# First CIN layer: field pairs formed from five shifted factors, four of them kept in SBUF, with alternating PSUM banks and a new select/keep/multiply schedule

A Trainium2 kernel in raw Bass, reviewed for correctness before it was run.

## The reference

~~~python
import numpy as np
import jax
import jax.numpy as jnp
def _softmax(x, axis=-1):
    return jax.nn.softmax(x, axis=axis)
def _gelu(x):
    return jax.nn.gelu(x, approximate=True)
def _silu(x):
    return jax.nn.silu(x)
def _sigmoid(x):
    return jax.nn.sigmoid(x)
def _layernorm(x, axis=-1, eps=1e-05):
    m = jnp.mean(x, axis=axis, keepdims=True)
    v = jnp.var(x, axis=axis, keepdims=True)
    return (x - m) / jnp.sqrt(v + eps)
def _scatter_add(tgt, idx, src, axis=0):
    return tgt.at[idx].add(src)
def _segment_sum(src, seg, n):
    return jax.ops.segment_sum(src, seg, n)
kernel_name = 'mk_dlrm_tower_d1_rec_r8_0f9653'
def setup_inputs(seed: int=0):
    np.random.seed(seed)
    _w = jnp.asarray
    def _rec_inputs():
        import jax
        import jax.numpy as jnp
        _tk = jax.random.key(seed)
        dense_ctx = jax.random.normal(jax.random.fold_in(_tk, 190), (2048, 16), jnp.float32)
        ids = jnp.stack([jax.random.randint(jax.random.fold_in(_tk, 200 + f), (2048,), 0, v, jnp.int32) for f, v in enumerate([125000, 12500, 1000, 12500, 12500, 125000, 125000, 1250, 1000, 125000, 1250, 12500, 12500, 125000, 1000, 12500, 1000, 125000, 1250, 12500, 1250, 12500, 1000, 1250, 1000, 12500, 125000, 1250, 1000, 12500, 125000, 125000, 1000, 1250, 1250, 12500, 1000, 12500, 125000])], axis=1)
        tbl_0 = 0.05 * jax.random.normal(jax.random.fold_in(_tk, 500 + 0), (125000, 16), jnp.float32)
        tbl_1 = 0.05 * jax.random.normal(jax.random.fold_in(_tk, 500 + 1), (12500, 16), jnp.float32)
        tbl_2 = 0.05 * jax.random.normal(jax.random.fold_in(_tk, 500 + 2), (1000, 16), jnp.float32)
        tbl_3 = 0.05 * jax.random.normal(jax.random.fold_in(_tk, 500 + 3), (12500, 16), jnp.float32)
        tbl_4 = 0.05 * jax.random.normal(jax.random.fold_in(_tk, 500 + 4), (12500, 16), jnp.float32)
        tbl_5 = 0.05 * jax.random.normal(jax.random.fold_in(_tk, 500 + 5), (125000, 16), jnp.float32)
        tbl_6 = 0.05 * jax.random.normal(jax.random.fold_in(_tk, 500 + 6), (125000, 16), jnp.float32)
        tbl_7 = 0.05 * jax.random.normal(jax.random.fold_in(_tk, 500 + 7), (1250, 16), jnp.float32)
        tbl_8 = 0.05 * jax.random.normal(jax.random.fold_in(_tk, 500 + 8), (1000, 16), jnp.float32)
        tbl_9 = 0.05 * jax.random.normal(jax.random.fold_in(_tk, 500 + 9), (125000, 16), jnp.float32)
        tbl_10 = 0.05 * jax.random.normal(jax.random.fold_in(_tk, 500 + 10), (1250, 16), jnp.float32)
        tbl_11 = 0.05 * jax.random.normal(jax.random.fold_in(_tk, 500 + 11), (12500, 16), jnp.float32)
        tbl_12 = 0.05 * jax.random.normal(jax.random.fold_in(_tk, 500 + 12), (12500, 16), jnp.float32)
        tbl_13 = 0.05 * jax.random.normal(jax.random.fold_in(_tk, 500 + 13), (125000, 16), jnp.float32)
        tbl_14 = 0.05 * jax.random.normal(jax.random.fold_in(_tk, 500 + 14), (1000, 16), jnp.float32)
        tbl_15 = 0.05 * jax.random.normal(jax.random.fold_in(_tk, 500 + 15), (12500, 16), jnp.float32)
        tbl_16 = 0.05 * jax.random.normal(jax.random.fold_in(_tk, 500 + 16), (1000, 16), jnp.float32)
        tbl_17 = 0.05 * jax.random.normal(jax.random.fold_in(_tk, 500 + 17), (125000, 16), jnp.float32)
        tbl_18 = 0.05 * jax.random.normal(jax.random.fold_in(_tk, 500 + 18), (1250, 16), jnp.float32)
        tbl_19 = 0.05 * jax.random.normal(jax.random.fold_in(_tk, 500 + 19), (12500, 16), jnp.float32)
        tbl_20 = 0.05 * jax.random.normal(jax.random.fold_in(_tk, 500 + 20), (1250, 16), jnp.float32)
        tbl_21 = 0.05 * jax.random.normal(jax.random.fold_in(_tk, 500 + 21), (12500, 16), jnp.float32)
        tbl_22 = 0.05 * jax.random.normal(jax.random.fold_in(_tk, 500 + 22), (1000, 16), jnp.float32)
        tbl_23 = 0.05 * jax.random.normal(jax.random.fold_in(_tk, 500 + 23), (1250, 16), jnp.float32)
        tbl_24 = 0.05 * jax.random.normal(jax.random.fold_in(_tk, 500 + 24), (1000, 16), jnp.float32)
        tbl_25 = 0.05 * jax.random.normal(jax.random.fold_in(_tk, 500 + 25), (12500, 16), jnp.float32)
        tbl_26 = 0.05 * jax.random.normal(jax.random.fold_in(_tk, 500 + 26), (125000, 16), jnp.float32)
        tbl_27 = 0.05 * jax.random.normal(jax.random.fold_in(_tk, 500 + 27), (1250, 16), jnp.float32)
        tbl_28 = 0.05 * jax.random.normal(jax.random.fold_in(_tk, 500 + 28), (1000, 16), jnp.float32)
        tbl_29 = 0.05 * jax.random.normal(jax.random.fold_in(_tk, 500 + 29), (12500, 16), jnp.float32)
        tbl_30 = 0.05 * jax.random.normal(jax.random.fold_in(_tk, 500 + 30), (125000, 16), jnp.float32)
        tbl_31 = 0.05 * jax.random.normal(jax.random.fold_in(_tk, 500 + 31), (125000, 16), jnp.float32)
        tbl_32 = 0.05 * jax.random.normal(jax.random.fold_in(_tk, 500 + 32), (1000, 16), jnp.float32)
        tbl_33 = 0.05 * jax.random.normal(jax.random.fold_in(_tk, 500 + 33), (1250, 16), jnp.float32)
        tbl_34 = 0.05 * jax.random.normal(jax.random.fold_in(_tk, 500 + 34), (1250, 16), jnp.float32)
        tbl_35 = 0.05 * jax.random.normal(jax.random.fold_in(_tk, 500 + 35), (12500, 16), jnp.float32)
        tbl_36 = 0.05 * jax.random.normal(jax.random.fold_in(_tk, 500 + 36), (1000, 16), jnp.float32)
        tbl_37 = 0.05 * jax.random.normal(jax.random.fold_in(_tk, 500 + 37), (12500, 16), jnp.float32)
        tbl_38 = 0.05 * jax.random.normal(jax.random.fold_in(_tk, 500 + 38), (125000, 16), jnp.float32)
        _rk = jax.random.fold_in(_tk, 7)
        W_top1 = 0.0606339 * jax.random.normal(jax.random.fold_in(_tk, 801), (272, 512), jnp.float32)
        W_top2 = 0.0441942 * jax.random.normal(jax.random.fold_in(_tk, 802), (512, 256), jnp.float32)
        W_top3 = 0.0625 * jax.random.normal(jax.random.fold_in(_tk, 803), (256, 1), jnp.float32)
        b_top1 = jnp.zeros((512,), jnp.float32)
        b_top2 = jnp.zeros((256,), jnp.float32)
        return (dense_ctx, ids, tbl_0, tbl_1, tbl_2, tbl_3, tbl_4, tbl_5, tbl_6, tbl_7, tbl_8, tbl_9, tbl_10, tbl_11, tbl_12, tbl_13, tbl_14, tbl_15, tbl_16, tbl_17, tbl_18, tbl_19, tbl_20, tbl_21, tbl_22, tbl_23, tbl_24, tbl_25, tbl_26, tbl_27, tbl_28, tbl_29, tbl_30, tbl_31, tbl_32, tbl_33, tbl_34, tbl_35, tbl_36, tbl_37, tbl_38, W_top1, b_top1, W_top2, b_top2, W_top3)
    dense_ctx, ids, tbl_0, tbl_1, tbl_2, tbl_3, tbl_4, tbl_5, tbl_6, tbl_7, tbl_8, tbl_9, tbl_10, tbl_11, tbl_12, tbl_13, tbl_14, tbl_15, tbl_16, tbl_17, tbl_18, tbl_19, tbl_20, tbl_21, tbl_22, tbl_23, tbl_24, tbl_25, tbl_26, tbl_27, tbl_28, tbl_29, tbl_30, tbl_31, tbl_32, tbl_33, tbl_34, tbl_35, tbl_36, tbl_37, tbl_38, W_top1, b_top1, W_top2, b_top2, W_top3 = _rec_inputs()
    def _L0_rec_setup():
        import jax, jax.numpy as jnp
        import numpy as np
        B, M, D = (1024, 39, 16)
        S1, S2 = (128, 128)
        def _cin_layer(x0, xk, W, b):
            out = jnp.einsum('bhd,bmd,shm->bsd', xk, x0, W) + b[None, :, None]
            return jax.nn.relu(out)
        key = jax.random.key(seed)
        k0, k1, k2 = jax.random.split(key, 3)
        x0 = jax.random.normal(k0, (B, M, D), dtype=jnp.float32)
        W1 = jax.random.normal(k1, (S1, M, M), dtype=jnp.float32) * 0.05
        b1 = jnp.zeros((S1,), dtype=jnp.float32)
        W2 = jax.random.normal(k2, (S2, S1, M), dtype=jnp.float32) * 0.05
        b2 = jnp.zeros((S2,), dtype=jnp.float32)
        return {'x0': x0, 'W1': W1, 'b1': b1, 'W2': W2, 'b2': b2}
    _L0_rec_all = _L0_rec_setup()
    _L0_rec_in = {k: v for k, v in _L0_rec_all.items() if k in ('W1', 'b1', 'W2', 'b2')}
    del _L0_rec_all
    return {'dense_ctx': dense_ctx, 'ids': ids, 'tbl_0': tbl_0, 'tbl_1': tbl_1, 'tbl_2': tbl_2, 'tbl_3': tbl_3, 'tbl_4': tbl_4, 'tbl_5': tbl_5, 'tbl_6': tbl_6, 'tbl_7': tbl_7, 'tbl_8': tbl_8, 'tbl_9': tbl_9, 'tbl_10': tbl_10, 'tbl_11': tbl_11, 'tbl_12': tbl_12, 'tbl_13': tbl_13, 'tbl_14': tbl_14, 'tbl_15': tbl_15, 'tbl_16': tbl_16, 'tbl_17': tbl_17, 'tbl_18': tbl_18, 'tbl_19': tbl_19, 'tbl_20': tbl_20, 'tbl_21': tbl_21, 'tbl_22': tbl_22, 'tbl_23': tbl_23, 'tbl_24': tbl_24, 'tbl_25': tbl_25, 'tbl_26': tbl_26, 'tbl_27': tbl_27, 'tbl_28': tbl_28, 'tbl_29': tbl_29, 'tbl_30': tbl_30, 'tbl_31': tbl_31, 'tbl_32': tbl_32, 'tbl_33': tbl_33, 'tbl_34': tbl_34, 'tbl_35': tbl_35, 'tbl_36': tbl_36, 'tbl_37': tbl_37, 'tbl_38': tbl_38, 'W_top1': W_top1, 'b_top1': b_top1, 'W_top2': W_top2, 'b_top2': b_top2, 'W_top3': W_top3, 'L0_rec_W1': _L0_rec_in['W1'], 'L0_rec_b1': _L0_rec_in['b1'], 'L0_rec_W2': _L0_rec_in['W2'], 'L0_rec_b2': _L0_rec_in['b2']}
def reference(dense_ctx, ids, tbl_0, tbl_1, tbl_2, tbl_3, tbl_4, tbl_5, tbl_6, tbl_7, tbl_8, tbl_9, tbl_10, tbl_11, tbl_12, tbl_13, tbl_14, tbl_15, tbl_16, tbl_17, tbl_18, tbl_19, tbl_20, tbl_21, tbl_22, tbl_23, tbl_24, tbl_25, tbl_26, tbl_27, tbl_28, tbl_29, tbl_30, tbl_31, tbl_32, tbl_33, tbl_34, tbl_35, tbl_36, tbl_37, tbl_38, W_top1, b_top1, W_top2, b_top2, W_top3, L0_rec_W1, L0_rec_b1, L0_rec_W2, L0_rec_b2):
    import jax
    import jax.numpy as jnp
    def _L0_rec_ref(x0, W1, b1, W2, b2):
        import jax, jax.numpy as jnp
        import numpy as np
        B, M, D = (1024, 39, 16)
        S1, S2 = (128, 128)
        def _cin_layer(x0, xk, W, b):
            out = jnp.einsum('bhd,bmd,shm->bsd', xk, x0, W) + b[None, :, None]
            return jax.nn.relu(out)
        x1 = _cin_layer(x0, x0, W1, b1)
        x2 = _cin_layer(x0, x1, W2, b2)
        p1 = x1.sum(axis=-1)
        p2 = x2.sum(axis=-1)
        return jnp.concatenate([p1, p2], axis=-1)
    e = jnp.stack([tbl_0[ids[:, 0]], tbl_1[ids[:, 1]], tbl_2[ids[:, 2]], tbl_3[ids[:, 3]], tbl_4[ids[:, 4]], tbl_5[ids[:, 5]], tbl_6[ids[:, 6]], tbl_7[ids[:, 7]], tbl_8[ids[:, 8]], tbl_9[ids[:, 9]], tbl_10[ids[:, 10]], tbl_11[ids[:, 11]], tbl_12[ids[:, 12]], tbl_13[ids[:, 13]], tbl_14[ids[:, 14]], tbl_15[ids[:, 15]], tbl_16[ids[:, 16]], tbl_17[ids[:, 17]], tbl_18[ids[:, 18]], tbl_19[ids[:, 19]], tbl_20[ids[:, 20]], tbl_21[ids[:, 21]], tbl_22[ids[:, 22]], tbl_23[ids[:, 23]], tbl_24[ids[:, 24]], tbl_25[ids[:, 25]], tbl_26[ids[:, 26]], tbl_27[ids[:, 27]], tbl_28[ids[:, 28]], tbl_29[ids[:, 29]], tbl_30[ids[:, 30]], tbl_31[ids[:, 31]], tbl_32[ids[:, 32]], tbl_33[ids[:, 33]], tbl_34[ids[:, 34]], tbl_35[ids[:, 35]], tbl_36[ids[:, 36]], tbl_37[ids[:, 37]], tbl_38[ids[:, 38]]], axis=1)
    z = _L0_rec_ref(e, L0_rec_W1, L0_rec_b1, L0_rec_W2, L0_rec_b2)
    z = z.reshape(z.shape[0], -1)
    h = jnp.concatenate([z, dense_ctx], axis=1)
    h = jnp.maximum(h @ W_top1 + b_top1, 0.0)
    h = jnp.maximum(h @ W_top2 + b_top2, 0.0)
    y = h @ W_top3
    return y
_drawn_inputs = setup_inputs
def setup_inputs(seed=0):
    import zlib
    import numpy as np
    out = dict(_drawn_inputs(seed))
    spreads = {'b_top1': (0.0, 0.1),
     'b_top2': (0.0, 0.1),
     'L0_rec_b1': (0.0, 0.1),
     'L0_rec_b2': (0.0, 0.1)}
    factors = {'tbl_0': 4.692,
     'tbl_1': 4.412,
     'tbl_2': 7.655,
     'tbl_3': 6.196,
     'tbl_4': 6.465,
     'tbl_5': 7.359,
     'tbl_6': 5.559,
     'tbl_7': 4.538,
     'tbl_8': 8.0,
     'tbl_9': 7.156,
     'tbl_10': 6.356,
     'tbl_11': 5.758,
     'tbl_12': 5.396,
     'tbl_14': 8.0,
     'tbl_15': 6.365,
     'tbl_16': 7.344,
     'tbl_17': 4.612,
     'tbl_18': 5.422,
     'tbl_19': 4.478,
     'tbl_20': 8.0,
     'tbl_21': 3.338,
     'tbl_22': 8.0,
     'tbl_23': 7.276,
     'tbl_24': 7.732,
     'tbl_25': 4.987,
     'tbl_26': 4.492,
     'tbl_27': 6.732,
     'tbl_28': 7.922,
     'tbl_29': 5.234,
     'tbl_30': 5.102,
     'tbl_31': 3.06,
     'tbl_32': 7.974,
     'tbl_33': 7.562,
     'tbl_34': 7.195,
     'tbl_35': 7.044,
     'tbl_36': 8.0,
     'tbl_37': 8.0,
     'tbl_38': 6.19,
     'tbl_13': 4.033}
    for name, (base, spread) in spreads.items():
        noise = np.random.default_rng([zlib.crc32(name.encode()), seed]).standard_normal(out[name].shape)
        drawn = base * np.exp(spread * noise) if base else spread * noise
        out[name] = jnp.asarray(drawn.astype(out[name].dtype))
    for name, factor in factors.items():
        out[name] = (out[name] * factor).astype(out[name].dtype)
    return out
~~~

## The kernel before

This version passed the check below.

~~~python
from contextlib import ExitStack
import concourse.bass as bass
from concourse import mybir
F32 = mybir.dt.float32
F32R = mybir.dt.float32r
I32 = mybir.dt.int32
ALU = mybir.AluOpType
ACT = mybir.ActivationFunctionType
AX = mybir.AxisListType
P = 128
M = 39
D = 16
S = 128
SHIFTS = (M + 1) // 2
PER = P // M
KT = -(-SHIFTS // PER)
KR = PER * M
WIDE = M + SHIFTS - 1
LOW = 64
XR = LOW + WIDE
USES = KT + 1
QUAD = 4
BANK = 4
NB = -(-M // BANK)
RING = 5
SLOTS = QUAD * NB
ACT_BANKS = (0, 3, 5, 7)
BLOCKS = [min(BANK, M - BANK * n) for n in range(NB)]
ACT_BLOCKS = [BLOCKS[n] if n in ACT_BANKS else 0 for n in range(NB)]
DVE_BLOCKS = [0 if n in ACT_BANKS else BLOCKS[n] for n in range(NB)]
NA = sum(ACT_BLOCKS)
NF = sum(DVE_BLOCKS)
ACT_UPTO = [sum(ACT_BLOCKS[:n + 1]) for n in range(NB)]
DVE_UPTO = [sum(DVE_BLOCKS[:n + 1]) for n in range(NB)]
LEAVES = NA + 1
ADDS = 5
SETS = 4
LAG = 2
PAIR = 2 * D
QUADS = PAIR // QUAD
PAIRB = PAIR * NB
EARLY = 8
SELECT = [2 + 4 * t for t in range(KT)]
MULTIPLY = [3 + 4 * t for t in range(KT)]
CONTRACT = [8 + 4 * t for t in range(KT)]
TURN, PLAIN, LOW0 = 29, 30, 31
RELU_X1, SPLIT_X1, SUM_X1, SUM_X2 = 33, 35, 38, 25
TURN_Z2, COPY_Z2, LAYER1, RELU_H1 = 32, 32, 38, 38
LAYER2, RELU_H2, LAYER3, COPY_Y = 2, 2, 6, 6
ARRANGE = 10
GATHERS = [(M - 15) * d // EARLY for d in range(EARLY + 1)] + [M - 15 + 15 * (d - EARLY) // (D - EARLY) for d in range(EARLY + 1, D + 1)]
def cin_kernel(nc, tables, ids, dense_t, sel, w1a, w1b, b1, w2, b2, wt1, bt1, wt2, bt2, wt3, out):
    B = ids.shape[0]
    NBLK = B // P
    ITERS = NBLK // 2
    DN = dense_t.shape[0]
    N1 = wt1.shape[1] // P
    N2 = wt2.shape[1] // P
    with ExitStack() as ctx:
        def sb(name, shape, dt=F32):
            return ctx.enter_context(nc.sbuf_tensor(name, shape, dt))
        def sem(name):
            return ctx.enter_context(nc.semaphore(name))
        w2h = sb("w2h", [P, M * S], F32R)
        w2l = sb("w2l", [P, M * S], F32R)
        leaves = sb("leaves", [P, SETS, LEAVES, S])
        leaves_flat = leaves[:].rearrange("p a b c -> p (a b c)")
        w2f = leaves_flat[:, 0:M * S]
        w1c = sb("w1c", [P, KT, S])
        w1t = sb("w1t", [P, KT, S])
        ident = sb("ident", [P, P])
        b1c = sb("b1c", [P, 1])
        b2r = sb("b2r", [P, S])
        idx = sb("idx", [P, 2, M], I32)
        emb = sb("emb", [P, 2, M * D])
        x0 = sb("x0", [P, 2, D, KR])
        xs = sb("xs", [XR, QUAD * P], F32R)
        sels = sb("sels", [XR, KT * KR], F32R)
        self_ = sb("self", [XR, KT * KR])
        fac = sb("fac", [P, QUAD * P])
        pair = sb("pair", [P, KT, QUAD * P])
        x1f = sb("x1f", [P, 2, QUAD * P])
        x1h = sb("x1h", [P, 2, QUAD * P], F32R)
        x1l = sb("x1l", [P, 2, QUAD * P], F32R)
        z1q = sb("z1q", [P, 2, QUAD, P])
        x2r = sb("x2r", [P, 2, QUAD, S])
        z2q = sb("z2q", [P, 2, QUAD, S])
        wt1s = sb("wt1s", [P, 3, N1 * P])
        wt2s = sb("wt2s", [P, N1, N2 * P])
        wt3s = sb("wt3s", [P, N2])
        bt1s = sb("bt1s", [P, N1])
        bt2s = sb("bt2s", [P, N2])
        dts = sb("dts", [DN, 2, P])
        z2t = sb("z2t", [S, P])
        h1 = sb("h1", [P, N1, P])
        h2 = sb("h2", [P, N2, P])
        yrow = sb("yrow", [1, 2, P])
        ps = ctx.enter_context(nc.psum_tensor("ps", [P, 8, 512], F32))
        TR, X1 = RING, RING + 2
        w1_in = sem("w1_in")
        b_in = sem("b_in")
        mlp_in = sem("mlp_in")
        w2_in = sem("w2_in")
        set_up = sem("set_up")
        w1_zero = sem("w1_zero")
        xs_zero = sem("xs_zero")
        w1_sum = sem("w1_sum")
        w2_high = sem("w2_high")
        w2_low = sem("w2_low")
        idx_in = [sem("idx_in0"), sem("idx_in1")]
        gathered = [sem("gathered0"), sem("gathered1")]
        x0_set = sem("x0_set")
        sel_in = sem("sel_in")
        sel_set = sem("sel_set")
        dense_in = [sem("dense_in0"), sem("dense_in1")]
        hi0_set = sem("hi0_set")
        lo0_set = sem("lo0_set")
        turned = sem("turned")
        fac_set = sem("fac_set")
        pair_set = sem("pair_set")
        x1_sum = sem("x1_sum")
        x1_set = sem("x1_set")
        high_set = sem("high_set")
        low_set = sem("low_set")
        z1q_set = sem("z1q_set")
        z1_set = sem("z1_set")
        bank_full = sem("bank_full")
        fma = sem("fma")
        scaled = sem("scaled")
        tree = sem("tree")
        x2_set = sem("x2_set")
        z2q_set = sem("z2q_set")
        z2_half = sem("z2_half")
        z2_set = sem("z2_set")
        m_turn = sem("m_turn")
        m_z2t = sem("m_z2t")
        m_h1 = sem("m_h1")
        m_r1 = sem("m_r1")
        m_h2 = sem("m_h2")
        m_r2 = sem("m_r2")
        m_y = sem("m_y")
        m_yc = sem("m_yc")
        y_out = [sem("y_out0"), sem("y_out1")]
        z1_half = sem("z1_half")
        MLP_LOADS = 6
        block = ctx.enter_context(nc.Block())
        def wait(eng, s, it, per, k):
            v = it * per + k
            if isinstance(v, int) and v <= 0:
                return
            eng.wait_ge(s, v)
        def iterations(eng, body):
            body(0, True, False)
            with eng.Fori(1, ITERS - 1) as it:
                body(it, False, False)
            body(ITERS - 1, False, True)
        out_rows = out.rearrange("(k b) a -> k (b a)", b=P)
        @block.sync
        def _(sp):
            for u in range(2):
                sp.dma_start(idx[:, u, :], ids[u * P:(u + 1) * P, :]).then_inc(idx_in[u], 16)
            sp.dma_start(self_[:, :], sel).then_inc(sel_in, 16)
            for u in range(2):
                sp.dma_start(dts[:, u, :], dense_t[:, u * P:(u + 1) * P]).then_inc(dense_in[u], 16)
            sp.dma_start(w1c[0:KR, :, :], w1a).then_inc(w1_in, 16)
            sp.wait_ge(w1_zero, 1)
            sp.dma_start(w1t[M:KR, 0, :], w1b[M:KR, 0, :]).then_inc(w1_in, 16)
            sp.dma_start(w1t[0:KR, 1:KT, :], w1b[:, 1:KT, :]).then_inc(w1_in, 16)
            sp.dma_start(b1c[:, :], b1.rearrange("(p a) -> p a", a=1)).then_inc(b_in, 16)
            sp.dma_start(w2f, w2).then_inc(w2_in, 16)
            sp.dma_start(b2r[:, :], b2.rearrange("(a s) -> a s", a=1).broadcast_to([P, S])).then_inc(b_in, 16)
            sp.dma_start(wt1s[:, 0:2, :], wt1[0:2 * P, :].rearrange("(k p) n -> p k n", p=P)).then_inc(mlp_in, 16)
            sp.dma_start(wt1s[0:DN, 2, :], wt1[2 * P:2 * P + DN, :]).then_inc(mlp_in, 16)
            sp.dma_start(wt2s[:, :, :], wt2.rearrange("(k p) n -> p k n", p=P)).then_inc(mlp_in, 16)
            sp.dma_start(wt3s[:, :], wt3).then_inc(mlp_in, 16)
            sp.dma_start(bt1s[:, :], bt1).then_inc(mlp_in, 16)
            sp.dma_start(bt2s[:, :], bt2).then_inc(mlp_in, 16)
            def body(it, first, last):
                for u in range(2):
                    if not first or u == 1:
                        blk = u - 1
                        v = blk % 2
                        wait(sp, m_yc, it, 2, blk + 1)
                        sp.dma_start(out_rows[bass.ds(it * 2 + blk, 1), :], yrow[0:1, v, :]).then_inc(y_out[v], 16)
                        if not (last and u == 1):
                            sp.dma_start(dts[:, v, :], dense_t[:, bass.ds((it * 2 + blk + 2) * P, P)]).then_inc(dense_in[v], 16)
                    if not last:
                        wait(sp, gathered[u], it, 16 * M, 16 * M)
                        sp.dma_start(idx[:, u, :], ids[bass.ds((it * 2 + u + 2) * P, P), :]).then_inc(idx_in[u], 16)
            iterations(sp, body)
            sp.wait_ge(m_yc, NBLK)
            sp.dma_start(out_rows[NBLK - 1:NBLK, :], yrow[0:1, 1, :]).then_inc(y_out[1], 16)
            for u in range(2):
                sp.wait_ge(y_out[u], 16 * ITERS)
        @block.gpsimd
        def _(pool):
            pool.memset(ident[:, :], 0.0).then_inc(set_up, 1)
            pool.wait_ge(set_up, 1)
            pool.affine_select(out=ident[:, :], in_=ident[:, :], compare_op=ALU.not_equal, fill=1.0, base=0,
                               pattern=[[-1, P]], channel_multiplier=1).then_inc(set_up, 1)
            def gather(u, f0, f1):
                for f in range(f0, f1):
                    pool.indirect_dma_start(
                        out=emb[:, u, f * D:(f + 1) * D], out_offset=None, in_=tables[f],
                        in_offset=bass.IndirectOffsetOnAxis(ap=idx[:, u, f:f + 1], axis=0)).then_inc(gathered[u], 16)
            def add_quads(it, blk, quads, quads_set, half, whole):
                u = blk % 2
                wait(pool, quads_set, it, QUADS, (blk + 1) * 4)
                pool.tensor_tensor(quads[:, u, 0:2, :], quads[:, u, 0:2, :], quads[:, u, 2:4, :], ALU.add).then_inc(half, 1)
                wait(pool, half, it, 2, blk + 1)
                pool.tensor_tensor(quads[:, u, 0, :], quads[:, u, 0, :], quads[:, u, 1, :], ALU.add).then_inc(whole, 1)
            def body(it, first, last):
                for t in range(PAIR):
                    u, d = divmod(t, D)
                    ahead = 1 if d < EARLY else 2
                    blk = u + ahead
                    v = blk % 2
                    if not (last and blk > 1):
                        if d == EARLY:
                            wait(pool, idx_in[v], it, 16, 16 * (blk // 2 + 1))
                            wait(pool, x0_set, it, 2 * PER, (blk - 1) * PER)
                    if d == D - 2:
                        add_quads(it, u, z1q, z1q_set, z1_half, z1_set)
                    if d == 3 and not (first and u == 0):
                        add_quads(it, u - 1, z2q, z2q_set, z2_half, z2_set)
                    r = t % SETS
                    wait(pool, scaled, it, PAIR * NA, (t + 1) * NA)
                    wait(pool, fma, it, PAIR * NF, (t + 1) * NF)
                    steps = [(leaves[:, r, 0:8, :], leaves[:, r, 8:16, :]),
                             (leaves[:, r, 0:4, :], leaves[:, r, 4:8, :]),
                             (leaves[:, r, 0:2, :], leaves[:, r, 2:4, :]),
                             (leaves[:, r, 0, :], leaves[:, r, 1, :]),
                             (leaves[:, r, 0, :], leaves[:, r, 16, :])]
                    for k, (a, b) in enumerate(steps):
                        if k:
                            wait(pool, tree, it, PAIR * ADDS, t * ADDS + k)
                        pool.tensor_tensor(a, a, b, ALU.add).then_inc(tree, 1)
                    if not (last and blk > 1):
                        done = M - 15 if ahead == 2 else -15
                        gather(v, GATHERS[d] - done, GATHERS[d + 1] - done)
            pool.wait_ge(idx_in[0], 16)
            gather(0, 0, M)
            pool.wait_ge(idx_in[1], 16)
            gather(1, 0, 15)
            iterations(pool, body)
            add_quads(ITERS - 1, 1, z2q, z2q_set, z2_half, z2_set)
        @block.scalar
        def _(act):
            def arrange(it, u, blk, j):
                wait(act, gathered[u], it, 16 * M, 16 * M * (blk // 2 + 1))
                wait(act, fma, it, PAIR * NF, (blk - 1) * D * NF)
                act.copy(x0[:, u, :, j * M:(j + 1) * M], emb[:, u, :].rearrange("p (f d) -> p d f", d=D)).then_inc(x0_set, 1)
            def plain_x0(it, q):
                wait(act, turned, it, QUADS * USES, q * USES + 1)
                act.copy(xs[0:WIDE, :], ps[0:WIDE, TR, :]).then_inc(hi0_set, 1)
                wait(act, pair_set, it, QUADS * KT, q * KT)
                act.copy(fac[0:KR, :], ps[0:KR, TR, :]).then_inc(fac_set, 1)
            def relu_x1(it, q):
                wait(act, x1_sum, it, QUADS, q + 1)
                wait(act, z1q_set, it, QUADS, q - 1)
                act.activation(x1f[:, q % 2, :], ps[:, X1, :], ACT.Relu, bias=b1c[:, :]).then_inc(x1_set, 1)
                wait(act, x1_set, it, QUADS, q + 1)
                wait(act, bank_full, it, PAIRB, (q - 1) * SLOTS)
                act.copy(x1h[:, q % 2, :], x1f[:, q % 2, :]).then_inc(high_set, 1)
            def relu_x2(it, t):
                quad = t // QUAD
                wait(act, tree, it, PAIR * ADDS, (t + 1) * ADDS)
                wait(act, z2q_set, it, QUADS, quad - 1)
                act.activation(x2r[:, quad % 2, t % QUAD, :], leaves[:, t % SETS, 0, :], ACT.Relu).then_inc(x2_set, 1)
            def relu_h1(it, blk):
                wait(act, m_h1, it, 2, blk + 1)
                for m in range(N1):
                    act.activation(h1[:, m, :], ps[:, X1, m * P:(m + 1) * P], ACT.Relu, bias=bt1s[:, m:m + 1]).then_inc(m_r1, 1)
            def relu_h2(it, blk):
                wait(act, m_h2, it, 2, blk + 1)
                for m in range(N2):
                    act.activation(h2[:, m, :], ps[:, X1, m * P:(m + 1) * P], ACT.Relu, bias=bt2s[:, m:m + 1]).then_inc(m_r2, 1)
            def copy_y(it, blk):
                wait(act, m_y, it, 2, blk + 1)
                wait(act, y_out[blk % 2], it, 16, 16 * (blk // 2))
                act.copy(yrow[0:1, blk % 2, :], ps[0:1, X1, 0:P]).then_inc(m_yc, 1)
            def body(it, first, last):
                for t in range(PAIR):
                    u, d = divmod(t, D)
                    r = t % SETS
                    wait(act, x2_set, it, PAIR, t - SETS + 1)
                    for n in range(NB):
                        if ACT_BLOCKS[n]:
                            wait(act, bank_full, it, PAIRB, t * NB + n + 1)
                        for k in range(ACT_BLOCKS[n]):
                            a = (ACT_UPTO[n - 1] if n else 0) + k
                            m = n * BANK + k
                            slot = LEAVES - 1 if a == 0 else a - 1
                            act.activation(leaves[:, r, slot, :], ps[:, n % RING, k * S:(k + 1) * S], ACT.Copy,
                                           scale=x0[:, u, d, m:m + 1]).then_inc(scaled, 1)
                        s = (t % QUAD) * NB + n
                        q = t // QUAD + 1
                        if n == 5 and not (first and t < LAG):
                            relu_x2(it, t - LAG)
                        if d == ARRANGE and n in (0, 2, 4) and not (last and u == 1):
                            arrange(it, (u + 1) % 2, u + 1, n // 2)
                        if s == PLAIN and not (last and q + 1 >= QUADS):
                            plain_x0(it, q + 1)
                        if not (first and u == 0):
                            if (q % 4, s) == (2, RELU_H1):
                                relu_h1(it, u - 1)
                            if (q % 4, s) == (3, RELU_H2):
                                relu_h2(it, u - 1)
                            if (q % 4, s) == (3, COPY_Y):
                                copy_y(it, u - 1)
                        if last and q == QUADS:
                            continue
                        if s == RELU_X1:
                            relu_x1(it, q)
            act.wait_ge(sel_in, 16)
            act.copy(sels[:, :], self_[:, :]).then_inc(sel_set, 1)
            act.wait_ge(w2_in, 16)
            act.copy(w2h[:, :], w2f).then_inc(w2_high, 1)
            act.wait_ge(b_in, 32)
            act.wait_ge(xs_zero, 1)
            for j in range(PER):
                arrange(0, 0, 0, j)
            plain_x0(0, 0)
            plain_x0(0, 1)
            relu_x1(0, 0)
            act.wait_ge(w2_low, 1)
            act.wait_ge(mlp_in, 16 * MLP_LOADS)
            iterations(act, body)
            for t in range(PAIR - LAG, PAIR):
                relu_x2(ITERS - 1, t)
            relu_h1(ITERS - 1, 1)
            relu_h2(ITERS - 1, 1)
            copy_y(ITERS - 1, 1)
        @block.vector
        def _(dve):
            def multiply(it, q, t):
                rows = KR if t < KT - 1 else (SHIFTS - PER * (KT - 1)) * M
                wait(dve, turned, it, QUADS * USES, q * USES + t + 2)
                if t == 0:
                    wait(dve, x1_sum, it, QUADS, q)
                dve.tensor_tensor(pair[0:rows, t, :], ps[0:rows, TR + (t + 1) % 2, :], fac[0:rows, :],
                                  ALU.mult).then_inc(pair_set, 1)
            def low_x0(it, q):
                wait(dve, hi0_set, it, QUADS, q + 1)
                wait(dve, fac_set, it, QUADS, q + 1)
                dve.tensor_tensor(xs[LOW:XR, :], ps[0:WIDE, TR, :], xs[0:WIDE, :].bitcast(F32),
                                  ALU.subtract).then_inc(lo0_set, 1)
            def split_x1(it, q):
                blk, quad = divmod(q, 4)
                wait(dve, high_set, it, QUADS, q + 1)
                wait(dve, bank_full, it, PAIRB, (q - 1) * SLOTS)
                dve.tensor_tensor(x1l[:, q % 2, :], x1f[:, q % 2, :], x1h[:, q % 2, :].bitcast(F32),
                                  ALU.subtract).then_inc(low_set, 1)
            def sum_x1(it, q):
                blk, quad = divmod(q, 4)
                if quad == 0:
                    wait(dve, m_h1, it, 2, blk - 1)
                dve.tensor_reduce(z1q[:, blk % 2, quad, :], x1f[:, q % 2, :].rearrange("p (d b) -> p b d", d=QUAD),
                                  AX.X, ALU.add).then_inc(z1q_set, 1)
            def sum_x2(it, quad):
                blk = quad // 4
                wait(dve, x2_set, it, PAIR, (quad + 1) * QUAD)
                if quad % 4 == 0:
                    wait(dve, m_turn, it, 2, blk - 1)
                dve.tensor_reduce(z2q[:, blk % 2, quad % 4, :], x2r[:, quad % 2, :, :].rearrange("p d s -> p s d"),
                                  AX.X, ALU.add).then_inc(z2q_set, 1)
            def body(it, first, last):
                for t in range(PAIR):
                    u, d = divmod(t, D)
                    r = t % SETS
                    for n in range(NB):
                        if DVE_BLOCKS[n]:
                            wait(dve, bank_full, it, PAIRB, t * NB + n + 1)
                        for k in range(DVE_BLOCKS[n]):
                            f = (DVE_UPTO[n - 1] if n else 0) + k
                            m = n * BANK + k
                            own = leaves[:, r, LEAVES - 2 + f % 2, :]
                            start = own
                            if f == 0:
                                start = b2r[:, :]
                                wait(dve, tree, it, PAIR * ADDS, (t - SETS + 1) * ADDS)
                            elif f == 1:
                                wait(dve, scaled, it, PAIR * NA, t * NA + 1)
                            else:
                                wait(dve, fma, it, PAIR * NF, t * NF + f - 1)
                            dve.scalar_tensor_tensor(out=own, in0=ps[:, n % RING, k * S:(k + 1) * S],
                                                     scalar=x0[:, u, d, m:m + 1], in1=start,
                                                     op0=ALU.mult, op1=ALU.add).then_inc(fma, 1)
                        s = (t % QUAD) * NB + n
                        q = t // QUAD + 1
                        if s == SUM_X2 and not (first and q == 1):
                            sum_x2(it, q - 2)
                        if s == LOW0 and not (last and q + 1 >= QUADS):
                            low_x0(it, q + 1)
                        if (q % 4, s) == (2, COPY_Z2) and not (first and u == 0):
                            copy_z2t(it, u - 1)
                        if last and q == QUADS:
                            continue
                        if s in MULTIPLY:
                            multiply(it, q, MULTIPLY.index(s))
                        if s == SPLIT_X1:
                            split_x1(it, q)
                        if s == SUM_X1:
                            sum_x1(it, q)
            def copy_z2t(it, blk):
                wait(dve, m_turn, it, 2, blk + 1)
                dve.tensor_copy(z2t[:, :], ps[:, TR + 1, 0:P]).then_inc(m_z2t, 1)
            dve.memset(w1t[0:KR, 0, :], 0.0).then_inc(w1_zero, 1)
            dve.memset(xs[:, :].bitcast(F32), 0.0).then_inc(xs_zero, 1)
            dve.wait_ge(w1_in, 48)
            dve.tensor_tensor(w1c[0:KR, :, :], w1c[0:KR, :, :], w1t[0:KR, :, :], ALU.add).then_inc(w1_sum, 1)
            dve.wait_ge(w2_high, 1)
            dve.tensor_tensor(w2l[:, :], w2f, w2h[:, :].bitcast(F32), ALU.subtract).then_inc(w2_low, 1)
            dve.wait_ge(b_in, 32)
            low_x0(0, 0)
            for t in range(KT):
                multiply(0, 0, t)
            low_x0(0, 1)
            split_x1(0, 0)
            sum_x1(0, 0)
            iterations(dve, body)
            sum_x2(ITERS - 1, QUADS - 1)
            copy_z2t(ITERS - 1, 1)
        @block.tensor
        def _(pe):
            def turn(it, q):
                blk, quad = divmod(q, 4)
                wait(pe, x0_set, it, 2 * PER, (blk + 1) * PER)
                wait(pe, pair_set, it, QUADS * KT, q * KT - 1)
                for i in range(QUAD):
                    mm = pe.transpose(ps[0:KR, TR, i * P:(i + 1) * P], x0[:, blk % 2, quad * QUAD + i, :],
                                      ident[:, :])
                mm.then_inc(turned, 1)
            def select(it, q, t):
                rows = KR if t < KT - 1 else (SHIFTS - PER * (KT - 1)) * M
                if t == 0:
                    wait(pe, lo0_set, it, QUADS, q + 1)
                    wait(pe, pair_set, it, QUADS * KT, q * KT)
                    if q % 4 == 3:
                        wait(pe, m_z2t, it, 2, q // 4)
                elif t > 1:
                    wait(pe, pair_set, it, QUADS * KT, q * KT + t - 1)
                pe.matmul(ps[0:rows, TR + (t + 1) % 2, :], sels[:, t * KR:t * KR + rows], xs[:, :], start=True,
                          stop=True).then_inc(turned, 1)
            def contract(it, q, t):
                rows = KR if t < KT - 1 else (SHIFTS - PER * (KT - 1)) * M
                wait(pe, pair_set, it, QUADS * KT, q * KT + t + 1)
                if t == 0:
                    wait(pe, x1_set, it, QUADS, q)
                    if q % 4 == 3:
                        wait(pe, m_yc, it, 2, q // 4)
                mm = pe.matmul(ps[:, X1, :], w1c[0:rows, t, :], pair[0:rows, t, :], start=(t == 0), stop=(t == KT - 1))
                if t == KT - 1:
                    mm.then_inc(x1_sum, 1)
            def turn_z2(it, blk):
                wait(pe, z2_set, it, 2, blk + 1)
                wait(pe, pair_set, it, QUADS * KT, min(blk * 4 + 7, QUADS) * KT)
                pe.transpose(ps[:, TR + 1, 0:P], z2q[:, blk % 2, 0, :], ident[:, :]).then_inc(m_turn, 1)
            def layer1(it, blk):
                u = blk % 2
                wait(pe, m_z2t, it, 2, blk + 1)
                wait(pe, z1_set, it, 2, blk + 1)
                wait(pe, x1_set, it, QUADS, min(blk * 4 + 7, QUADS))
                wait(pe, dense_in[u], it, 16, 16 * (blk // 2 + 1))
                zin = [(wt1s[:, 0, :], z1q[:, u, 0, :]), (wt1s[:, 1, :], z2t[:, :]), (wt1s[0:DN, 2, :], dts[:, u, :])]
                for m in range(N1):
                    for k, (w, x) in enumerate(zin):
                        mm = pe.matmul(ps[:, X1, m * P:(m + 1) * P], w[:, m * P:(m + 1) * P], x, start=(k == 0), stop=(k == 2))
                mm.then_inc(m_h1, 1)
            def layer2(it, blk):
                wait(pe, m_r1, it, 2 * N1, (blk + 1) * N1)
                for m in range(N2):
                    for k in range(N1):
                        mm = pe.matmul(ps[:, X1, m * P:(m + 1) * P], wt2s[:, k, m * P:(m + 1) * P], h1[:, k, :],
                                       start=(k == 0), stop=(k == N1 - 1))
                mm.then_inc(m_h2, 1)
            def layer3(it, blk):
                wait(pe, m_r2, it, 2 * N2, (blk + 1) * N2)
                for k in range(N2):
                    mm = pe.matmul(ps[0:1, X1, 0:P], wt3s[:, k:k + 1], h2[:, k, :], start=(k == 0), stop=(k == N2 - 1))
                mm.then_inc(m_y, 1)
            def body(it, first, last):
                for t in range(PAIR):
                    u = t // D
                    for n in range(NB):
                        s = (t % QUAD) * NB + n
                        q = t // QUAD + 1
                        if s == TURN and not (last and q + 1 >= QUADS):
                            turn(it, q + 1)
                        if not (first and u == 0):
                            if (q % 4, s) == (2, TURN_Z2):
                                turn_z2(it, u - 1)
                            if (q % 4, s) == (2, LAYER1):
                                layer1(it, u - 1)
                            if (q % 4, s) == (3, LAYER2):
                                layer2(it, u - 1)
                            if (q % 4, s) == (3, LAYER3):
                                layer3(it, u - 1)
                        if not (last and q == QUADS):
                            if s in SELECT:
                                select(it, q, SELECT.index(s))
                            if s in CONTRACT:
                                contract(it, q, CONTRACT.index(s))
                        if s == 0:
                            wait(pe, low_set, it, QUADS, q)
                            wait(pe, high_set, it, QUADS, q)
                        g = t * NB + n - RING
                        tt, nn = divmod(g, NB)
                        if nn in ACT_BANKS:
                            wait(pe, scaled, it, PAIR * NA, tt * NA + ACT_UPTO[nn])
                        else:
                            wait(pe, fma, it, PAIR * NF, tt * NF + DVE_UPTO[nn])
                        par, at = (t // QUAD) % 2, (t % QUAD) * P
                        hi, lo = x1h[:, par, at:at + P], x1l[:, par, at:at + P]
                        w = slice(n * BANK * S, (n * BANK + BLOCKS[n]) * S)
                        dst = ps[:, n % RING, 0:BLOCKS[n] * S]
                        pe.matmul(dst, hi, w2h[:, w], start=True, stop=False)
                        pe.matmul(dst, hi, w2l[:, w], start=False, stop=False)
                        pe.matmul(dst, lo, w2h[:, w], start=False, stop=True).then_inc(bank_full, 1)
            pe.wait_ge(set_up, 2)
            pe.wait_ge(w1_sum, 1)
            pe.wait_ge(sel_set, 1)
            turn(0, 0)
            for t in range(KT):
                select(0, 0, t)
                if t:
                    contract(0, 0, t - 1)
            contract(0, 0, KT - 1)
            turn(0, 1)
            pe.wait_ge(w2_low, 1)
            pe.wait_ge(mlp_in, 16 * MLP_LOADS)
            iterations(pe, body)
            turn_z2(ITERS - 1, 1)
            layer1(ITERS - 1, 1)
            layer2(ITERS - 1, 1)
            layer3(ITERS - 1, 1)
def kernel(**inputs):
    import numpy as np
    import concourse.bacc as bacc
    from concourse.bass_utils import run_bass_kernel_spmd
    a = {k: np.asarray(v) for k, v in inputs.items()}
    i = np.tile(np.arange(M), PER)[:, None]
    k = (np.arange(KR) // M)[:, None] + PER * np.arange(KT)[None, :]
    j = (i + k) % M
    row = np.arange(XR)[:, None, None] % LOW
    sel = (row == k.T[None] + i[:, 0]) * np.ones(1, np.float32)
    w1 = a["L0_rec_W1"].transpose(1, 2, 0)
    arrays = {f"tbl_{f}": a[f"tbl_{f}"] for f in range(M)}
    arrays |= {
        "ids": a["ids"], "dense_t": a["dense_ctx"].T, "sel": sel.reshape(XR, -1),
        "w1a": w1[i, j], "w1b": w1[j, i], "b1": a["L0_rec_b1"],
        "w2": a["L0_rec_W2"].transpose(1, 2, 0).reshape(S, M * S), "b2": a["L0_rec_b2"],
        "wt1": a["W_top1"], "bt1": a["b_top1"].reshape(-1, P).T, "wt2": a["W_top2"],
        "bt2": a["b_top2"].reshape(-1, P).T, "wt3": a["W_top3"].reshape(-1, P).T,
    }
    arrays = {n: np.ascontiguousarray(x) for n, x in arrays.items()}
    nc = bacc.Bacc("TRN2", target_bir_lowering=False, num_devices=1)
    ap = {n: nc.dram_tensor(n, x.shape, mybir.dt.from_np(x.dtype), kind="ExternalInput").ap() for n, x in arrays.items()}
    out = nc.dram_tensor("y", (a["ids"].shape[0], 1), F32, kind="ExternalOutput").ap()
    tables = [ap[f"tbl_{f}"] for f in range(M)]
    cin_kernel(nc, tables, *(ap[n] for n in ("ids", "dense_t", "sel", "w1a", "w1b", "b1", "w2", "b2", "wt1", "bt1", "wt2",
                                             "bt2", "wt3")), out)
    r = run_bass_kernel_spmd(nc, [arrays], core_ids=[0])
    return r.results[0]["y"]
~~~

## The change

The first layer needs every unordered pair of the 39 fields once. Instead of building seven shifted copies and multiplying each with the plain one, this version builds four shifted factors (`SHIFT`) and forms the seven pair groups as products between factors (`EDGES`). That cuts the selection matmuls from seven to four per quad. ScalarE keeps factors 0 to 3 in `fac`, VectorE multiplies a PSUM factor with a kept one, and consecutive factors alternate between banks `TR` and `TR + 1`.

~~~diff
--- before.py
+++ after.py
@@ -10,16 +10,20 @@
 P = 128
 M = 39
 D = 16
 S = 128
-SHIFTS = (M + 1) // 2
 PER = P // M
-KT = -(-SHIFTS // PER)
 KR = PER * M
-WIDE = M + SHIFTS - 1
+SHIFT = [(0, 0, 0), (1, 4, 6), (3, 15, 14), (10, 20, 27), (0, 17)]
+EDGES = [(0, 1), (0, 2), (1, 2), (0, 3), (1, 3), (2, 3), (0, 4)]
+KT = len(EDGES)
+USES = len(SHIFT)
+KEPT = USES - 1
+ROWS = [M * len(SHIFT[g]) for _, g in EDGES]
 LOW = 64
-XR = LOW + WIDE
-USES = KT + 1
+XR = LOW + M
+COUNTED = sorted(min((b - a) % M, (a - b) % M) for f, g in EDGES for a, b in zip(SHIFT[f], SHIFT[g]))
+assert COUNTED == list(range((M + 1) // 2)), "every pair of fields once"
 QUAD = 4
 BANK = 4
 NB = -(-M // BANK)
 RING = 5
@@ -39,12 +43,12 @@
 PAIR = 2 * D
 QUADS = PAIR // QUAD
 PAIRB = PAIR * NB
 EARLY = 8
-SELECT = [2 + 4 * t for t in range(KT)]
+SELECT = [1, 5, 12, 24]
 MULTIPLY = [3 + 4 * t for t in range(KT)]
 CONTRACT = [8 + 4 * t for t in range(KT)]
-TURN, PLAIN, LOW0 = 29, 30, 31
+TURN, PLAIN, LOW0 = 28, 30, 31
 RELU_X1, SPLIT_X1, SUM_X1, SUM_X2 = 33, 35, 38, 25
 TURN_Z2, COPY_Z2, LAYER1, RELU_H1 = 32, 32, 38, 38
 LAYER2, RELU_H2, LAYER3, COPY_Y = 2, 2, 6, 6
 ARRANGE = 10
@@ -74,11 +78,11 @@
         idx = sb("idx", [P, 2, M], I32)
         emb = sb("emb", [P, 2, M * D])
         x0 = sb("x0", [P, 2, D, KR])
         xs = sb("xs", [XR, QUAD * P], F32R)
-        sels = sb("sels", [XR, KT * KR], F32R)
-        self_ = sb("self", [XR, KT * KR])
-        fac = sb("fac", [P, QUAD * P])
+        sels = sb("sels", [XR, KEPT * KR], F32R)
+        self_ = sb("self", [XR, KEPT * KR])
+        fac = sb("fac", [P, KEPT, QUAD * P])
         pair = sb("pair", [P, KT, QUAD * P])
         x1f = sb("x1f", [P, 2, QUAD * P])
         x1h = sb("x1h", [P, 2, QUAD * P], F32R)
         x1l = sb("x1l", [P, 2, QUAD * P], F32R)
@@ -163,10 +167,10 @@
             for u in range(2):
                 sp.dma_start(dts[:, u, :], dense_t[:, u * P:(u + 1) * P]).then_inc(dense_in[u], 16)
             sp.dma_start(w1c[0:KR, :, :], w1a).then_inc(w1_in, 16)
             sp.wait_ge(w1_zero, 1)
-            sp.dma_start(w1t[M:KR, 0, :], w1b[M:KR, 0, :]).then_inc(w1_in, 16)
-            sp.dma_start(w1t[0:KR, 1:KT, :], w1b[:, 1:KT, :]).then_inc(w1_in, 16)
+            sp.dma_start(w1t[M:ROWS[-1], KT - 1, :], w1b[M:ROWS[-1], KT - 1, :]).then_inc(w1_in, 16)
+            sp.dma_start(w1t[0:KR, 0:KT - 1, :], w1b[:, 0:KT - 1, :]).then_inc(w1_in, 16)
             sp.dma_start(b1c[:, :], b1.rearrange("(p a) -> p a", a=1)).then_inc(b_in, 16)
             sp.dma_start(w2f, w2).then_inc(w2_in, 16)
             sp.dma_start(b2r[:, :], b2.rearrange("(a s) -> a s", a=1).broadcast_to([P, S])).then_inc(b_in, 16)
             sp.dma_start(wt1s[:, 0:2, :], wt1[0:2 * P, :].rearrange("(k p) n -> p k n", p=P)).then_inc(mlp_in, 16)
@@ -251,11 +255,14 @@
                 wait(act, fma, it, PAIR * NF, (blk - 1) * D * NF)
                 act.copy(x0[:, u, :, j * M:(j + 1) * M], emb[:, u, :].rearrange("p (f d) -> p d f", d=D)).then_inc(x0_set, 1)
             def plain_x0(it, q):
                 wait(act, turned, it, QUADS * USES, q * USES + 1)
-                act.copy(xs[0:WIDE, :], ps[0:WIDE, TR, :]).then_inc(hi0_set, 1)
+                act.copy(xs[0:M, :], ps[0:M, TR + q % 2, :]).then_inc(hi0_set, 1)
                 wait(act, pair_set, it, QUADS * KT, q * KT)
-                act.copy(fac[0:KR, :], ps[0:KR, TR, :]).then_inc(fac_set, 1)
+                act.copy(fac[0:KR, 0, :], ps[0:KR, TR + q % 2, :]).then_inc(fac_set, 1)
+            def keep_factor(it, q, g):
+                wait(act, turned, it, QUADS * USES, q * USES + g + 1)
+                act.copy(fac[0:KR, g, :], ps[0:KR, TR + (q + g) % 2, :]).then_inc(fac_set, 1)
             def relu_x1(it, q):
                 wait(act, x1_sum, it, QUADS, q + 1)
                 wait(act, z1q_set, it, QUADS, q - 1)
                 act.activation(x1f[:, q % 2, :], ps[:, X1, :], ACT.Relu, bias=b1c[:, :]).then_inc(x1_set, 1)
@@ -309,8 +316,10 @@
                             if (q % 4, s) == (3, COPY_Y):
                                 copy_y(it, u - 1)
                         if last and q == QUADS:
                             continue
+                        if s in SELECT[:KEPT - 1]:
+                            keep_factor(it, q, SELECT.index(s) + 1)
                         if s == RELU_X1:
                             relu_x1(it, q)
             act.wait_ge(sel_in, 16)
             act.copy(sels[:, :], self_[:, :]).then_inc(sel_set, 1)
@@ -320,10 +329,12 @@
             act.wait_ge(xs_zero, 1)
             for j in range(PER):
                 arrange(0, 0, 0, j)
             plain_x0(0, 0)
+            for g in range(1, KEPT):
+                keep_factor(0, 0, g)
+            relu_x1(0, 0)
             plain_x0(0, 1)
-            relu_x1(0, 0)
             act.wait_ge(w2_low, 1)
             act.wait_ge(mlp_in, 16 * MLP_LOADS)
             iterations(act, body)
             for t in range(PAIR - LAG, PAIR):
@@ -333,18 +344,21 @@
             copy_y(ITERS - 1, 1)
         @block.vector
         def _(dve):
             def multiply(it, q, t):
-                rows = KR if t < KT - 1 else (SHIFTS - PER * (KT - 1)) * M
-                wait(dve, turned, it, QUADS * USES, q * USES + t + 2)
+                rows, (f, g) = ROWS[t], EDGES[t]
+                if g < KEPT:
+                    wait(dve, fac_set, it, QUADS * KEPT, q * KEPT + g + 1)
+                else:
+                    wait(dve, turned, it, QUADS * USES, q * USES + g + 1)
                 if t == 0:
                     wait(dve, x1_sum, it, QUADS, q)
-                dve.tensor_tensor(pair[0:rows, t, :], ps[0:rows, TR + (t + 1) % 2, :], fac[0:rows, :],
+                dve.tensor_tensor(pair[0:rows, t, :], ps[0:rows, TR + (q + g) % 2, :], fac[0:rows, f, :],
                                   ALU.mult).then_inc(pair_set, 1)
             def low_x0(it, q):
                 wait(dve, hi0_set, it, QUADS, q + 1)
-                wait(dve, fac_set, it, QUADS, q + 1)
-                dve.tensor_tensor(xs[LOW:XR, :], ps[0:WIDE, TR, :], xs[0:WIDE, :].bitcast(F32),
+                wait(dve, fac_set, it, QUADS * KEPT, q * KEPT + 1)
+                dve.tensor_tensor(xs[LOW:XR, :], ps[0:M, TR + q % 2, :], xs[0:M, :].bitcast(F32),
                                   ALU.subtract).then_inc(lo0_set, 1)
             def split_x1(it, q):
                 blk, quad = divmod(q, 4)
                 wait(dve, high_set, it, QUADS, q + 1)
@@ -403,10 +417,10 @@
                         if s == SUM_X1:
                             sum_x1(it, q)
             def copy_z2t(it, blk):
                 wait(dve, m_turn, it, 2, blk + 1)
-                dve.tensor_copy(z2t[:, :], ps[:, TR + 1, 0:P]).then_inc(m_z2t, 1)
-            dve.memset(w1t[0:KR, 0, :], 0.0).then_inc(w1_zero, 1)
+                dve.tensor_copy(z2t[:, :], ps[:, TR, 0:P]).then_inc(m_z2t, 1)
+            dve.memset(w1t[0:KR, KT - 1, :], 0.0).then_inc(w1_zero, 1)
             dve.memset(xs[:, :].bitcast(F32), 0.0).then_inc(xs_zero, 1)
             dve.wait_ge(w1_in, 48)
             dve.tensor_tensor(w1c[0:KR, :, :], w1c[0:KR, :, :], w1t[0:KR, :, :], ALU.add).then_inc(w1_sum, 1)
             dve.wait_ge(w2_high, 1)
@@ -414,10 +428,10 @@
             dve.wait_ge(b_in, 32)
             low_x0(0, 0)
             for t in range(KT):
                 multiply(0, 0, t)
+            split_x1(0, 0)
             low_x0(0, 1)
-            split_x1(0, 0)
             sum_x1(0, 0)
             iterations(dve, body)
             sum_x2(ITERS - 1, QUADS - 1)
             copy_z2t(ITERS - 1, 1)
@@ -427,24 +441,24 @@
                 blk, quad = divmod(q, 4)
                 wait(pe, x0_set, it, 2 * PER, (blk + 1) * PER)
                 wait(pe, pair_set, it, QUADS * KT, q * KT - 1)
                 for i in range(QUAD):
-                    mm = pe.transpose(ps[0:KR, TR, i * P:(i + 1) * P], x0[:, blk % 2, quad * QUAD + i, :],
+                    mm = pe.transpose(ps[0:KR, TR + q % 2, i * P:(i + 1) * P], x0[:, blk % 2, quad * QUAD + i, :],
                                       ident[:, :])
                 mm.then_inc(turned, 1)
-            def select(it, q, t):
-                rows = KR if t < KT - 1 else (SHIFTS - PER * (KT - 1)) * M
-                if t == 0:
+            def select(it, q, g):
+                rows = M * len(SHIFT[g])
+                if g == 1:
                     wait(pe, lo0_set, it, QUADS, q + 1)
                     wait(pe, pair_set, it, QUADS * KT, q * KT)
                     if q % 4 == 3:
                         wait(pe, m_z2t, it, 2, q // 4)
-                elif t > 1:
-                    wait(pe, pair_set, it, QUADS * KT, q * KT + t - 1)
-                pe.matmul(ps[0:rows, TR + (t + 1) % 2, :], sels[:, t * KR:t * KR + rows], xs[:, :], start=True,
+                elif g > 2:
+                    wait(pe, pair_set, it, QUADS * KT, q * KT + 1 + max(t for t in range(KT) if EDGES[t][1] == g - 2))
+                pe.matmul(ps[0:rows, TR + (q + g) % 2, :], sels[:, (g - 1) * KR:(g - 1) * KR + rows], xs[:, :], start=True,
                           stop=True).then_inc(turned, 1)
             def contract(it, q, t):
-                rows = KR if t < KT - 1 else (SHIFTS - PER * (KT - 1)) * M
+                rows = ROWS[t]
                 wait(pe, pair_set, it, QUADS * KT, q * KT + t + 1)
                 if t == 0:
                     wait(pe, x1_set, it, QUADS, q)
                     if q % 4 == 3:
@@ -454,9 +468,9 @@
                     mm.then_inc(x1_sum, 1)
             def turn_z2(it, blk):
                 wait(pe, z2_set, it, 2, blk + 1)
                 wait(pe, pair_set, it, QUADS * KT, min(blk * 4 + 7, QUADS) * KT)
-                pe.transpose(ps[:, TR + 1, 0:P], z2q[:, blk % 2, 0, :], ident[:, :]).then_inc(m_turn, 1)
+                pe.transpose(ps[:, TR, 0:P], z2q[:, blk % 2, 0, :], ident[:, :]).then_inc(m_turn, 1)
             def layer1(it, blk):
                 u = blk % 2
                 wait(pe, m_z2t, it, 2, blk + 1)
                 wait(pe, z1_set, it, 2, blk + 1)
@@ -497,9 +511,9 @@
                             if (q % 4, s) == (3, LAYER3):
                                 layer3(it, u - 1)
                         if not (last and q == QUADS):
                             if s in SELECT:
-                                select(it, q, SELECT.index(s))
+                                select(it, q, SELECT.index(s) + 1)
                             if s in CONTRACT:
                                 contract(it, q, CONTRACT.index(s))
                         if s == 0:
                             wait(pe, low_set, it, QUADS, q)
@@ -520,13 +534,14 @@
             pe.wait_ge(set_up, 2)
             pe.wait_ge(w1_sum, 1)
             pe.wait_ge(sel_set, 1)
             turn(0, 0)
+            select(0, 0, 1)
+            select(0, 0, 2)
             for t in range(KT):
-                select(0, 0, t)
-                if t:
-                    contract(0, 0, t - 1)
-            contract(0, 0, KT - 1)
+                contract(0, 0, t)
+                if t == 0 or t == 2:
+                    select(0, 0, 3 + t // 2)
             turn(0, 1)
             pe.wait_ge(w2_low, 1)
             pe.wait_ge(mlp_in, 16 * MLP_LOADS)
             iterations(pe, body)
@@ -538,13 +553,12 @@
     import numpy as np
     import concourse.bacc as bacc
     from concourse.bass_utils import run_bass_kernel_spmd
     a = {k: np.asarray(v) for k, v in inputs.items()}
-    i = np.tile(np.arange(M), PER)[:, None]
-    k = (np.arange(KR) // M)[:, None] + PER * np.arange(KT)[None, :]
-    j = (i + k) % M
+    field = np.array([[(i + k) % M for k in (*SHIFT[g], 0)[:PER] for i in range(M)] for g in range(USES)])
+    i, j = (field[[e[n] for e in EDGES]].T for n in range(2))
     row = np.arange(XR)[:, None, None] % LOW
-    sel = (row == k.T[None] + i[:, 0]) * np.ones(1, np.float32)
+    sel = (row == field[None, 1:]) * np.ones(1, np.float32)
     w1 = a["L0_rec_W1"].transpose(1, 2, 0)
     arrays = {f"tbl_{f}": a[f"tbl_{f}"] for f in range(M)}
     arrays |= {
         "ids": a["ids"], "dense_t": a["dense_ctx"].T, "sel": sel.reshape(XR, -1),
~~~

## The check

The check is the build for the chip, then a run in the instruction-level simulator with its race detector on. The run must end, and the outputs must be finite and agree with the reference within bounds. The ways it can end:

A. it passes
B. a data race: two accesses to the same memory (SBUF, PSUM or DRAM) that nothing orders, a PSUM bank conflict among them
C. a semaphore race: a wait that different increments can meet, or an increment or clear that is not ordered with a wait and can change what the wait sees
D. deadlock or hang: instructions wait on each other for ever, whether the build finds the cycle, the simulator stops, or the run times out
E. NaN or inf turns up in an output or on the way
F. wrong values: finite, but they differ from the reference by more than the check allows
G. a read of memory that was never written or still holds another tile's data, or an access out of bounds
H. the build refuses the kernel: no space, an operand or instruction that the hardware rules do not allow, or a check of the builder such as low-precision accumulation
I. the chip stops the program with an error

## The review, before the run

**Pair cover and weights.** The edge differences mod 39 are 1,4,6 / 3,15,14 / 2,11,8 / 10,19,12 / 9,16,18 / 7,5,13 / 0,17. These are 0 to 19 once each, so the assert holds. `field` is [5,117], `i` and `j` are [117,7], and `sel` is [103,4,117], which matches `self_` at [103,468]. Shift 0 lies in rows 0:39 of edge 6. There `w1t` keeps the memset zero, so the diagonal weight is not doubled. Rows 39:78 get `w1b`, and rows 78:117 are zero and unused because `ROWS[6]` is 78. Three DMAs still meet `wait_ge(w1_in, 48)`.

**Banks 5 and 6.** Use g of quad q sits in `TR + (q + g) % 2`. With five uses per quad and eight quads per trip, the bank alternates on every use, across trips too. Each overwrite was checked against the readers of the previous occupant:
- `select` g=1 replaces g=4 of quad q-1 and waits `pair_set` ≥ 7q.
- g=2 replaces the turned x0. Its readers end with `low_x0`, and g=1 already waited `lo0_set` ≥ q+1 on the same engine.
- g=3 waits for 7q+1 (edge 0). g=4 waits for 7q+3 (edges 1 and 2).
- `turn(q)` replaces g=3 of quad q-1 and waits for 7q-1, so edges 3 to 5 are done.

**ScalarE against VectorE on one bank.** The Trainium skill's page "PSUM — Partial Sum Buffer" says that even two reads collide there. `multiply` with g<4 waits `fac_set` ≥ 4q+g+1, so ScalarE's copy has finished. `low_x0` waits 4q+1, after both copies in `plain_x0`. Factor 4 and the z2 transpose are read by VectorE alone.

**z2 transpose in bank `TR`.** It runs at q%4==2, s=32. `turn(q+1)` has just used `TR+1`, and bank `TR` held g=4 of quad q. The wait value is `min(blk*4+7, QUADS)*KT` = 7(q+1), which covers it. `select(3,1)` next writes `TR` and waits `m_z2t` ≥ 2·it + q//4. The epilogue waits for all 56 products of the trip.

**`fac`.** Slot 0 is rewritten after `pair_set` ≥ 7q. Slots 1 to 3 are rewritten later on the same engine, so the same wait covers them. Slot 3 is never read; this is wasted work only.

**`xs`.** `plain_x0(q+1)` waits `turned` ≥ 5(q+1)+1, which implies that select 4 of quad q finished. Rows 39:64 stay at the initial memset, so nothing unwritten is read. `keep_factor` reads 117 rows only of g=1..3, which are 117 rows wide. Factor 4 is read on 78 rows.

**Counts.** Per quad there are 1+4 `turned`, 1+3 `fac_set`, 7 `pair_set`, and one each of `hi0_set` and `lo0_set`. Each has one incrementing engine. In the last trip, the `continue` at q=8 drops keep, multiply and relu, and PE's guard drops select and contract.

**Deadlock.** Selects are at slots 1, 5, 12, 24 and keeps at 1, 5, 12. Multiplies are at 3..27, contracts at 8..32, turn at 28, plain at 30, low at 31. Every PE wait names a consumer operation at an earlier slot. Every consumer wait names a PE operation at the same or an earlier slot, issued before that slot's main matmuls. In the prologue, PE runs select 3 after contract 0 and select 4 after contract 2. `relu_x1(0, 0)` and `split_x1(0, 0)` both precede the quad 1 work on their engines, and no cycle results.

**Space and numerics.** SBUF totals about 172,000 bytes per partition, under the roughly 208 KiB that the Trainium skill's page "SBUF — State Buffer" gives as usable. Both factors of some products now come from the high/low split, which loses little more than before. Matmul shapes (117 or 78 columns, 512 moving) are unchanged; K falls from 122 to 103.

**Least trusted place.** `select` g=2 has no wait of its own and relies on the wait made at g=1. PE program order closes that.

Chances: A 0.90, B 0.03, C 0.01, D 0.02, E 0.005, F 0.02, G 0.005, H 0.01, I 0.00.

Forecast: A

## The result

The version passed the check.

## Why

The version passed. No run with a part left out is shown, so the reasons below come from counting the code; the failures named are worked out and not run.

**Alternating banks.** Use g of quad q lies in `TR + (q + g) % 2`. There are five uses per quad, an odd number, so g=4 of one quad and the turned x0 of the next also fall in different banks. With an even number of uses, `turn` would land in the bank of the last factor, and its wait of `q * KT - 1` products would not cover the last edge.

**Overwrites by TensorE.** In `select`, g=1 waits for `q * KT` products, so factor 4 of the previous quad is finished. g=3 waits for 7q+1, because only edge 0 reads factor 1 in PSUM. g=4 waits for 7q+3, because edges 1 and 2 read factor 2. Using `g - 3` in place of `g - 2` for g=4 would give 7q+1, which by itself does not cover the reads of factor 2; in this schedule `contract` of edge 2, issued before it on TensorE, already waits for 7q+3 and would still cover them.

**Two readers of one bank.** ScalarE copies a factor and VectorE then multiplies from the same bank. `wait(dve, fac_set, it, QUADS * KEPT, q * KEPT + g + 1)` lets the multiply start only after that copy. Waiting on `turned` there would let both engines read at once. This also gives the copy of factor 3 a use: the slot is never read, but its `fac_set` increment orders edges 3 to 5.

**Changed counts.** `fac_set` now rises by four per quad, and `low_x0` waits for `q * KEPT + 1`, the copy of the plain factor. The old value `q + 1` with a period of `QUADS` would be met too early from quad 1 on.

**Last edge.** Edge 6 waits only on `turned`, yet reads `fac[0:rows, f, :]` with f=0. Edges before it on VectorE have already waited for all four copies of the quad.

**z2 transpose.** `turn_z2` runs at q=2 and q=6 of a trip, after `turn(it, q + 1)` has filled `TR + 1`. It now writes `TR`, whose last reader is edge 6 of quad q; its wait is 21 or 49 products, which is 7(q+1). Left in `TR + 1`, it would overwrite x0 before `plain_x0` and `low_x0` were sure to have read it. The next writer of `TR`, g=1 of quad 3 or 7, waits on `m_z2t`.

**Values.** The seven edges give the differences 0 to 19 once each. The diagonal is in rows 0:39 of edge 6, where `dve.memset(w1t[0:KR, KT - 1, :], 0.0)` keeps the second weight at zero. Had the memset stayed on edge 0, those rows of `w1t` would have been read unwritten.

The result does not settle which waits are strictly needed, how close the error comes to the bound, or whether the version is faster.

## On a chip

A simulator pass leaves open how the float32r split and selection round on silicon, which nothing shown measures. The Trainium skill's page "PSUM — Partial Sum Buffer" says that the chip does not arbitrate when two engines meet on one bank and quadrant, so the new ScalarE and VectorE reads of banks 5 and 6 depend on the semaphore order in the code. No chip run of this version is shown.

## The review in hindsight

The forecast was right. The deciding step was to list, for each overwrite of banks 5 and 6, the previous occupant and its last reader, and to set the wait value beside it: 7q, 7q+1, 7q+3 and 7q-1. The second was to see that every VectorE product that reads factor 1, 2 or 3 in PSUM waits on `fac_set`, which separates the two readers of a bank.

The deadlock paragraph has a real gap. It says "Every consumer wait names a PE operation at the same or an earlier slot", but the consumers also wait on each other: `multiply` and `low_x0` wait for ScalarE's `fac_set`, and `plain_x0` waits for VectorE's `pair_set`. Those waits close the same way. Keeps at slots 1, 5 and 12 come before the multiplies at 3, 7 and 15 that first need them; the last multiply at 27 comes before `plain_x0` at 30, which comes before `low_x0` at 31.

The review also calls slot 3 of `fac` "wasted work only". The stored data is unused, but the increment of that copy is what edges 3 to 5 wait for, so the copy could not simply be deleted. Edge 6's read of `fac` slot 0 without its own `fac_set` wait was not discussed; program order on VectorE covers it.

## What to carry to other kernels

When a change alters how many times per round a semaphore rises or a bank is used, recompute every wait on it, including the period passed for one loop trip. For alternating PSUM banks, list the occupants in order across the round's end, and check each overwrite against the last reader of the occupant it replaces, side users such as an occasional transpose included. Where two engines read one bank, look for a semaphore between the reads, and before calling a copy useless check who waits on its increment.
